# A change to a kernel

A Trainium2 kernel in Tile for eight cores. Each change is traced through the code before it is run; then its result is given, and at the end why.

## The inputs

From the reference program:

~~~python
kernel_name = 'mk_seq_postln_d1_jaxref_r4_c802eb'
_drawn_inputs = setup_float32
def setup_float32(seed: int=0):
    np.random.seed(seed)
    _w = jnp.asarray
    def _L0_attn_setup():
        import jax, jax.numpy as jnp
        import numpy as np
        import math
        D_MODEL = 512
        NUM_HEADS = 16
        HEAD_DIM = D_MODEL // NUM_HEADS
        key = jax.random.key(0)
        k_x, k_wqkv, k_bqkv, k_wo, k_bo = jax.random.split(key, 5)
        B, S = (2, 512)
        scale = 1.0 / math.sqrt(D_MODEL)
        return {'x': jax.random.normal(k_x, (B, S, D_MODEL), dtype=jnp.float32), 'w_qkv': jax.random.normal(k_wqkv, (3 * D_MODEL, D_MODEL), dtype=jnp.float32) * scale, 'b_qkv': jax.random.normal(k_bqkv, (3 * D_MODEL,), dtype=jnp.float32) * 0.01, 'w_out': jax.random.normal(k_wo, (D_MODEL, D_MODEL), dtype=jnp.float32) * scale, 'b_out': jax.random.normal(k_bo, (D_MODEL,), dtype=jnp.float32) * 0.01}
    _L0_attn_in = _L0_attn_setup()
    def _L0_ffn_setup():
        import jax, jax.numpy as jnp
        import numpy as np
        @jax.custom_vjp
        def ste_sign(x):
            return jnp.sign(x)
        def _ste_fwd(x):
            return (jnp.sign(x), None)
        def _ste_bwd(_, g):
            return (g,)
        ste_sign.defvjp(_ste_fwd, _ste_bwd)
        D_MODEL = 512
        D_HIDDEN = 2048
        key = jax.random.key(0)
        k_x, k_up, k_dn = jax.random.split(key, 3)
        x = jax.random.normal(k_x, (2, 512, D_MODEL), dtype=jnp.float32)
        up_weight = jax.random.normal(k_up, (D_HIDDEN, D_MODEL), dtype=jnp.float32) * 0.02
        down_weight = jax.random.normal(k_dn, (D_MODEL, D_HIDDEN), dtype=jnp.float32) * 0.02
        up_scale = jnp.ones((D_HIDDEN,), dtype=jnp.float32)
        down_scale = jnp.ones((D_MODEL,), dtype=jnp.float32)
        output_scale = jnp.ones((1,), dtype=jnp.float32)
        return {'x': x, 'up_weight': up_weight, 'down_weight': down_weight, 'up_scale': up_scale, 'down_scale': down_scale, 'output_scale': output_scale}
    _L0_ffn_in = _L0_ffn_setup()
    _d = {'L0_attn_x': _L0_attn_in['x'], 'L0_attn_w_qkv': _L0_attn_in['w_qkv'], 'L0_attn_b_qkv': _L0_attn_in['b_qkv'], 'L0_attn_w_out': _L0_attn_in['w_out'], 'L0_attn_b_out': _L0_attn_in['b_out'], 'L0_ffn_up_weight': _L0_ffn_in['up_weight'], 'L0_ffn_down_weight': _L0_ffn_in['down_weight'], 'L0_ffn_up_scale': _L0_ffn_in['up_scale'], 'L0_ffn_down_scale': _L0_ffn_in['down_scale'], 'L0_ffn_output_scale': _L0_ffn_in['output_scale']}
    _x0 = _d['L0_attn_x']
    _d['L0_attn_x'] = jax.random.normal(jax.random.fold_in(jax.random.key(0), 1), (2, 1024, 512), dtype=_x0.dtype)
    del _x0
    return _d
def setup_float32(seed=0):
    import zlib
    import numpy as np
    out = dict(_drawn_inputs(seed))
    spreads = {'L0_ffn_up_scale': (1.0, 0.2), 'L0_ffn_down_scale': (1.0, 0.2)}
    factors = {'L0_attn_b_qkv': 6.112, 'L0_attn_b_out': 6.961}
    for name, (base, spread) in spreads.items():
        noise = np.random.default_rng([zlib.crc32(name.encode()), seed]).standard_normal(out[name].shape)
        drawn = base * np.exp(spread * noise) if base else spread * noise
        out[name] = jnp.asarray(drawn.astype(out[name].dtype))
    for name, factor in factors.items():
        out[name] = (out[name] * factor).astype(out[name].dtype)
    return out
def setup_inputs():
    return {k: jnp.asarray(v).astype(jnp.bfloat16) for k, v in setup_float32(0).items()}
~~~

## The kernel

This version passes the check below.

~~~python
import math
import concourse.bass as bass
import concourse.tile as tile
from concourse import mybir
from concourse.libnrt import (
    PhysicalAddress,
    get_dma_mask_from_physical,
    logical_to_physical_core_id,
)
F32 = mybir.dt.float32
BF16 = mybir.dt.bfloat16
ACT = mybir.ActivationFunctionType
ALU = mybir.AluOpType
ENG = mybir.EngineType
T = 1024
HD = 32
EPS = 1e-5
DN0, WSZ = 2048, 4096
LOGZ = 40.0
def input_shard_spec():
    four = ("core_b", "hbm")
    return {
        "L0_attn_x": ("core_a", None, None),
        "L0_attn_w_out": (None, four),
        "L0_ffn_up_weight": (four, None),
        "L0_ffn_down_weight": (None, four),
        "L0_ffn_up_scale": (four,),
    }
def _phys(arm, rank):
    lg = arm.logical - arm.logical % 8 + rank
    return logical_to_physical_core_id(lg, arm.node_id_4, trn_type="TRN2")
def _transfers(arm, jobs):
    me = _phys(arm, arm.logical % 8)
    b = arm.logical % 8 // 4 * 4
    places = {_phys(arm, b + i) for i in range(4)}
    taken, out = 0, []
    for e, moves, per, sem in jobs:
        pd = me ^ e
        assert pd in places
        free = get_dma_mask_from_physical(me, pd) & ~taken
        mine = [i for i in range(16) if free >> i & 1][:per]
        assert len(mine) == per
        mask = sum(1 << i for i in mine)
        taken |= mask
        pa = PhysicalAddress.from_phys(pd)
        pieces = [
            ([src], [bass.Dst(dst, rid=pa.rid, pnc=pa.pnc, write_sem=sem)]) for src, dst in moves
        ]
        if len(pieces) == 1:
            (srcs, (dst,)) = pieces[0]
            out.append(bass.RemoteDMATransfer(dma_engine_mask=mask, src=srcs[0], dst=dst))
        else:
            out.append(bass.RemoteDMATransfer(dma_engine_mask=mask, pieces=pieces))
    return out
def _to_root(arm, src, dst, per, sem):
    me, pd = _phys(arm, arm.logical % 8), _phys(arm, 0)
    free = get_dma_mask_from_physical(me, pd)
    mask = sum(1 << i for i in [i for i in range(16) if free >> i & 1][:per])
    pa = PhysicalAddress.from_phys(pd)
    return [
        bass.RemoteDMATransfer(
            dma_engine_mask=mask, src=src,
            dst=bass.Dst(dst, rid=pa.rid, pnc=pa.pnc, write_sem=sem),
        )
    ]
def kernel(tc, ins, outs):
    nc = tc.nc
    x = ins["L0_attn_x"]
    wqkv = ins["L0_attn_w_qkv"]
    bqkv = ins["L0_attn_b_qkv"]
    wo = ins["L0_attn_w_out"]
    bo = ins["L0_attn_b_out"]
    up = ins["L0_ffn_up_weight"]
    dn = ins["L0_ffn_down_weight"]
    ups = ins["L0_ffn_up_scale"]
    dns = ins["L0_ffn_down_scale"]
    osc = ins["L0_ffn_output_scale"]
    out = outs[0]
    POOL = [ENG.Pool]
    scale = 1.0 / math.sqrt(HD)
    with (
        tc.sbuf_pool(name="const", bufs=1) as cp,
        tc.sbuf_pool(name="work", bufs=2) as wp,
        tc.psum_pool(name="pss", bufs=2) as pS,
        tc.psum_pool(name="pso", bufs=1) as pO,
        tc.psum_pool(name="pst", bufs=2) as pT,
        tc.manual_schedule(engines={ENG.PE, ENG.Activation, ENG.DVE, ENG.Pool, ENG.SP}),
    ):
        nc.scalar.preload_act_table_set("natural_log_exp_and_others")
        xn = cp.tile([128, 8, 512], BF16, name="xn")
        xv = x[0].rearrange("(t p) d -> p t d", p=128)
        wn = cp.tile([128, 3, 512], BF16, name="wn")
        upn = cp.tile([128, 4, 512], BF16, name="upn")
        dnn = cp.tile([128, 4, 512], BF16, name="dnn")
        won = cp.tile([128, 4, 128], BF16, name="won")
        bqk = cp.tile([128, 2], BF16, name="bqk")
        bv = cp.tile([128, 128], BF16, name="bv")
        bot = cp.tile([128, 512], BF16, name="bot")
        ost = cp.tile([128, 1], BF16, name="ost")
        xr = cp.tile([128, 2, 512], BF16, name="xr")
        usb = cp.tile([128, 512], BF16, name="usb")
        dsb = cp.tile([128, 512], BF16, name="dsb")
        pid = nc.sync.partition_id()
        g = pid % 4
        nc.scalar.dma_start(out=xn[:, 0:2, :], in_=xv[:, 0:2, :])
        nc.scalar.dma_start(out=xn[:, 2:4, :], in_=xv[:, 2:4, :])
        nc.sync.dma_start(
            out=wn[:], in_=wqkv[:].rearrange("(i e) d -> e i d", i=3)[bass.ds(g * 128, 128)]
        )
        with nc.allow_non_contiguous_dma(reason="small vectors"):
            nc.sync.dma_start(
                out=bqk[:], in_=bqkv[:].rearrange("(i p) -> p i", i=3)[bass.ds(g * 128, 128), 0:2]
            )
        nc.sync.dma_start(
            out=bv[:], in_=bqkv[bass.ds(g * 128 + 1024, 128)].unsqueeze(0).to_broadcast([128, 128])
        )
        nc.sync.dma_start(out=xn[:, 4:8, :], in_=xv[:, 4:8, :])
        nc.sync.dma_start(out=usb[:], in_=ups[:].unsqueeze(0).to_broadcast([128, 512]))
        nc.sync.dma_start(out=dsb[:], in_=dns[:].unsqueeze(0).to_broadcast([128, 512]))
        nc.sync.dma_start(out=dnn[:], in_=dn[:].rearrange("(i p) h -> p i h", p=128))
        nc.sync.dma_start(
            out=xr[:], in_=x[0].rearrange("(c q) d -> q c d", c=2)[bass.ds(g * 128, 128)]
        )
        nc.sync.dma_start(out=bot[:], in_=bo[:].unsqueeze(0).to_broadcast([128, 512]))
        nc.sync.dma_start(out=ost[:], in_=osc[:].unsqueeze(0).to_broadcast([128, 1]))
        wrm = cp.tile([128, 512], BF16, name="wrm")
        nc.vector.memset(wrm[:], 0.0)
        ident = cp.tile([128, 128], BF16, name="ident")
        nc.vector.memset(ident[:], 1.0)
        nc.gpsimd.affine_select(
            out=ident[:], in_=ident[:], compare_op=ALU.is_equal, fill=0.0, base=0,
            pattern=[[-1, 128]], channel_multiplier=1,
        )
        cmask = cp.tile([128, 128], BF16, name="cmask")
        nc.vector.memset(cmask[:], 3e38)
        nc.gpsimd.affine_select(
            out=cmask[:], in_=cmask[:], compare_op=ALU.is_ge, fill=0.0, base=0,
            pattern=[[1, 128]], channel_multiplier=-1,
        )
        nc.gpsimd.dma_start(out=upn[:], in_=up[:].rearrange("(i p) d -> p i d", p=128))
        nc.gpsimd.dma_start(out=won[:], in_=wo[:].rearrange("(i p) d -> p i d", p=128))
        ones = cp.tile([128, 32], BF16, name="ones")
        nc.vector.memset(ones[:], 1.0)
        allones = cp.tile([128, 128], BF16, name="allones")
        nc.gpsimd.memset(allones[:], 1.0)
        nmask = cp.tile([128, 128], BF16, name="nmask")
        nc.gpsimd.memset(nmask[:], 3e38)
        nc.gpsimd.affine_select(
            out=nmask[:], in_=nmask[:], compare_op=ALU.is_ge, fill=-3e38, base=0,
            pattern=[[-1, 128]], channel_multiplier=1,
        )
        fine = [cp.tile([128, 1], BF16, name=f"fine{c}") for c in range(2)]
        hsel = cp.tile([128, 2], F32, name="hsel")
        nc.vector.memset(hsel[:], 0.0)
        for j in range(4):
            nc.vector.memset(hsel[32 * j : 32 * j + 32, j % 2 : j % 2 + 1], 1.0)
        unsafe = [cp.tile([1, 1], mybir.dt.int32, name=f"unsafe{c}") for c in range(2)]
        epst = cp.tile([128, 1], F32, name="epst")
        nc.vector.memset(epst[:], EPS)
        Wo = cp.tile([128, 512], BF16, name="Wo")
        Wor = cp.tile([128, 3, 512], BF16, name="Wor")
        Wm = cp.tile([128, WSZ], BF16, name="Wm")
        Wr = cp.tile([128, 3, WSZ], BF16, name="Wr")
        OTr = [cp.tile([128, 4, 128], BF16, name=f"OTr{c}") for c in range(2)]
        FinL = [cp.tile([128, 3, 512], BF16, name=f"FinL{c}") for c in range(2)]
        FinX = [[cp.tile([128, 512], BF16, name=f"FinX{c}{q}") for q in range(4)] for c in range(2)]
        for c in range(2):
            nc.gpsimd.memset(FinL[c][:].bitcast(F32), 0.0)
            for q in range(4):
                nc.gpsimd.memset(FinX[c][q][:].bitcast(F32), 0.0)
        def W(s, lo, hi):
            return Wm[:, lo:hi] if s == 0 else Wr[:, s - 1, lo:hi]
        def WO(s):
            return Wo[:] if s == 0 else Wor[:, s - 1]
        pw = pS.tile([128, 2, 512], F32, name="pw", tag="S")
        for i in range(8):
            nc.tensor.matmul(pw[:, i % 2, :], lhsT=wrm[:, 0:128], rhs=wrm[:], start=True, stop=True)
        with tc.collective(
            replica_groups=[list(range(8))],
            shared_outs=[Wor[:], Wr[:], OTr[0][:], OTr[1][:], *[t[:] for t in FinL + FinX[0] + FinX[1]]],
            sems=21,
        ) as cc:
            s_o1, s_o2, s_o3, s_a1, s_a2, s_a3, s_b1, s_b2, s_b3, *rest = cc.sems
            s_o, s_f = rest[0:2], [rest[2:7], rest[7:12]]
            xT = cp.tile([128, 4, T], BF16, name="xT")
            wT = cp.tile([128, 4, 384], BF16, name="wT")
            QT = cp.tile([128, T], BF16, name="QT")
            KT = [cp.tile([128, T], BF16, name=f"KT{i}") for i in range(2)]
            V = cp.tile([128, 8, 128], BF16, name="V")
            bqkf = cp.tile([128, 2], F32, name="bqkf")
            bksel = cp.tile([128, 2], F32, name="bksel")
            ostf = cp.tile([128, 1], F32, name="ostf")
            xrf = cp.tile([128, 2, 512], F32, name="xrf")
            def x_transpose(c, pool, tag, engines):
                for h in range(2):
                    p = pool.tile([128, 4, 256], BF16, name="pxt", tag=tag)
                    for t in range(2):
                        for k in range(4):
                            nc.tensor.transpose(
                                p[:, k, t * 128 : t * 128 + 128],
                                xn[:, c * 4 + h * 2 + t, k * 128 : k * 128 + 128],
                                ident[:],
                            )
                    lo = c * 512 + h * 256
                    engines[h](out=xT[:, :, lo : lo + 256], in_=p[:])
                    yield
            def run(gen):
                for _ in gen:
                    pass
            def w_transpose(i, eng):
                p = pT.tile([128, 4, 128], BF16, name="pwt", tag="t")
                for k in range(4):
                    nc.tensor.transpose(p[:, k, :], wn[:, i, k * 128 : k * 128 + 128], ident[:])
                eng(out=wT[:, :, i * 128 : i * 128 + 128], in_=p[:])
            def qk_proj(i, c):
                sl = slice(c * 512, c * 512 + 512)
                if c == 0:
                    p = pO.tile([128, 512], F32, name="pqk", tag="o")
                else:
                    p = pT.tile([128, 512], F32, name="pqk", tag="t")
                for k in range(4):
                    nc.tensor.matmul(
                        p[:], lhsT=wT[:, k, i * 128 : i * 128 + 128], rhs=xT[:, k, sl],
                        start=k == 0, stop=k == 3,
                    )
                    if k == 1:
                        yield
                yield
                if i == 0:
                    if c == 0:
                        nc.scalar.activation(
                            out=QT[:, sl], in_=p[:], func=ACT.Identity, bias=bqkf[:, 0:1]
                        )
                    else:
                        nc.vector.tensor_scalar(
                            out=QT[:, sl], in0=p[:], scalar1=bqkf[:, 0:1], scalar2=None, op0=ALU.add
                        )
                else:
                    for h in range(2):
                        k_copy(h, sl, p)
                yield
            def k_copy(h, sl, p):
                nc.vector.tensor_scalar(
                    out=KT[h][:, sl], in0=p[:], scalar1=hsel[:, h : h + 1],
                    scalar2=bksel[:, h : h + 1], op0=ALU.mult, op1=ALU.add,
                )
            def k_first():
                for sl, pool, tag in ((slice(0, 128), pO, "z"), (slice(128, 512), pT, "t")):
                    p = pool.tile([128, sl.stop - sl.start], F32, name="pqk", tag=tag)
                    for k in range(4):
                        nc.tensor.matmul(
                            p[:], lhsT=wT[:, k, 128:256], rhs=xT[:, k, sl], start=k == 0, stop=k == 3
                        )
                    for h in range(2):
                        k_copy(h, sl, p)
            def v_proj(c):
                p = pT.tile([128, 4, 128], F32, name="pv", tag="t")
                for t in range(4):
                    for k in range(4):
                        nc.tensor.matmul(
                            p[:, t, :], lhsT=xT[:, k, c * 512 + t * 128 : c * 512 + t * 128 + 128],
                            rhs=wT[:, k, 256:384], start=k == 0, stop=k == 3,
                        )
                    if t % 2:
                        yield
                nc.vector.tensor_tensor(
                    out=V[:, c * 4 : c * 4 + 4, :], in0=p[:],
                    in1=bv[:].unsqueeze(1).to_broadcast([128, 4, 128]), op=ALU.add,
                )
                yield
            vcopy, acopy = nc.vector.tensor_copy, nc.scalar.copy
            run(x_transpose(0, pS, "S", (vcopy, acopy)))
            w_transpose(0, vcopy)
            w_transpose(1, acopy)
            w_transpose(2, vcopy)
            nc.vector.tensor_copy(out=bqkf[:], in_=bqk[:])
            nc.vector.tensor_scalar(
                out=bksel[:], in0=hsel[:], scalar1=bqkf[:, 1:2], scalar2=None, op0=ALU.mult
            )
            sgn = [cp.tile([128, 4, 512], BF16, name=f"sgn{i}") for i in range(2)]
            def sign(i, lo=0, hi=512):
                nc.scalar.activation(
                    out=sgn[i][:, :, lo:hi], in_=(upn, dnn)[i][:, :, lo:hi], func=ACT.Sign
                )
            def sign_on(i, lo, hi):
                src, dst = (upn, dnn)[i][:, :, lo:hi], sgn[i][:, :, lo:hi]
                nc.vector.tensor_scalar(
                    out=dst, in0=src, scalar1=2.0**64, scalar2=2.0**-69, op0=ALU.mult, op1=ALU.min
                )
                nc.vector.tensor_scalar(
                    out=dst, in0=dst, scalar1=-(2.0**-69), scalar2=2.0**69, op0=ALU.max, op1=ALU.mult
                )
            sign(0, 0, 128)
            run(qk_proj(0, 0))
            k_first()
            def wo_prep():
                p = pT.tile([128, 4, 128], BF16, name="pwo", tag="t")
                for i in range(4):
                    nc.tensor.transpose(p[:, i, :], won[:, i, :], ident[:])
                nc.vector.tensor_copy(out=Wo[:], in_=p[:].rearrange("p a b -> p (a b)"))
            def sign_prep(w):
                scl = (usb, dsb)[w]
                for k in range(4):
                    p = pT.tile([128, 4, 128], BF16, name="pup", tag="t")
                    for i in range(4):
                        nc.tensor.transpose(p[:, i, :], sgn[w][:, i, k * 128 : k * 128 + 128], ident[:])
                    nc.vector.tensor_tensor(
                        out=Wm[:, w * DN0 + k * 512 : w * DN0 + k * 512 + 512],
                        in0=p[:].rearrange("p a b -> p (a b)"), in1=scl[:], op=ALU.mult,
                    )
                    yield
            def w_direct(s1, s2, src, dst):
                for arm in tc.SwitchCoreId(POOL):
                    cc.remote_dma_fused(
                        _transfers(
                            arm,
                            [
                                (e, [(a, d[:, e - 1]) for a, d in zip(src, dst)], n, s.sem)
                                for e, s, n in ((2, s2, 8), (1, s1, 8))
                            ],
                        )
                    )
            def w_forward(s3, src):
                for arm in tc.SwitchCoreId(POOL):
                    cc.remote_dma_fused(
                        _transfers(arm, [(1, [(a[:, 1], a[:, 2]) for a in src], 16, s3.sem)])
                    )
            OTs = [cp.tile([128, 512], BF16, name=f"OTs{c}") for c in range(2)]
            steps = [(0, kb) for kb in range(4)] + [(1, kb) for kb in range(8)]
            def check(c, lz):
                top = wp.tile([128, 1], F32, name="top")
                nc.vector.tensor_reduce(
                    out=top[:], in_=lz[:], axis=mybir.AxisListType.X, op=ALU.max,
                    apply_absolute_value=True,
                )
                nc.vector.tensor_scalar(
                    out=fine[c][:], in0=top[:], scalar1=LOGZ, scalar2=None, op0=ALU.is_le
                )
            def flag(c):
                if c:
                    pc = pS.tile([128, 2, 512], F32, name="s", tag="S")[0:1, 0, 0:1]
                else:
                    pc = pT.tile([1, 1], F32, name="pc", tag="t")[:]
                nc.tensor.matmul(pc, lhsT=fine[c][:], rhs=ones[:, 0:1], start=True, stop=True)
                nc.vector.tensor_scalar(
                    out=unsafe[c][:], in0=pc, scalar1=127.5, scalar2=None, op0=ALU.is_lt
                )
            def load_flag(c):
                return nc.values_load(
                    unsafe[c][:], engines=[ENG.PE, ENG.Activation, ENG.DVE],
                    skip_runtime_bounds_check_because="a comparison's result, only branched on",
                )
            def guarded(c):
                both = pS.tile([128, 2, 512], F32, name="s", tag="S")
                po, pz = both[:, 0], both[:, 1]
                mrow = wp.tile([128, 4, 4], F32, name="mrow")
                for t in range(4):
                    hi = c * 512 + t * 128 + 128
                    q = c * 512 + t * 128
                    for j in range(4):
                        pr, jj = j % 2, j // 2
                        s = pS.tile([128, 2, 512], F32, name="s", tag="S")
                        row = s[:].rearrange("p a b -> p (a b)")
                        for lo in range(0, hi, 512):
                            top = min(lo + 512, hi)
                            nc.tensor.matmul(
                                row[:, lo:top], lhsT=QT[64 * jj : 64 * jj + 64, q : q + 128],
                                rhs=KT[pr][64 * jj : 64 * jj + 64, lo:top],
                                start=True, stop=True,
                            )
                        nc.vector.tensor_tensor(
                            out=row[:, q:hi], in0=row[:, q:hi], in1=nmask[:], op=ALU.min
                        )
                        nc.vector.reduce_max(
                            out=mrow[:, t, j : j + 1], in_=row[:, 0:hi], axis=mybir.AxisListType.X
                        )
                dg = wp.tile([128, 4, 512], BF16, name="dg", bufs=1)
                for t in range(4):
                    for j in range(4):
                        nc.vector.tensor_scalar(
                            out=dg[:, j, t * 128 : t * 128 + 128], in0=ident[:],
                            scalar1=mrow[:, t, j : j + 1], scalar2=-1.0, op0=ALU.mult, op1=ALU.mult,
                        )
                qm = wp.tile([128, 2, 512], BF16, name="qm", bufs=1)
                km = wp.tile([128, 2, T], BF16, name="km", bufs=1)
                osel = wp.tile([128, 2], F32, name="osel", bufs=1)
                nc.vector.tensor_scalar(
                    out=osel[:], in0=hsel[:], scalar1=1 / 32, scalar2=None, op0=ALU.mult
                )
                for pr in range(2):
                    nc.vector.tensor_scalar(
                        out=km[:, pr, :], in0=KT[pr][:], scalar1=osel[:, 1 - pr : 2 - pr],
                        scalar2=None, op0=ALU.add,
                    )
                    for jj in range(2):
                        neg = pS.tile([128, 2, 512], F32, name="s", tag="S")
                        nc.tensor.matmul(
                            neg[:, 0, :], lhsT=allones[:], rhs=dg[:, jj * 2 + pr, :],
                            start=True, stop=True,
                        )
                        for h in range(2):
                            rows = slice(64 * jj + 32 * h, 64 * jj + 32 * h + 32)
                            nc.vector.tensor_copy(
                                out=qm[rows, pr, :],
                                in_=QT[rows, c * 512 : c * 512 + 512] if h == pr else neg[rows, 0, :],
                            )
                for kb in range(4 * c + 4):
                    off = max(0, kb - 4 * c) * 128
                    w = 512 - off
                    pt = wp.tile([128, 4, 512], BF16, name="gpt", bufs=2)
                    for pr in range(2):
                        s = pS.tile([128, 2, 512], F32, name="s", tag="S")
                        for jj in range(2):
                            rows = slice(64 * jj, 64 * jj + 64)
                            nc.tensor.matmul(
                                s[:, jj, :w], lhsT=km[rows, pr, kb * 128 : kb * 128 + 128],
                                rhs=qm[rows, pr, off:], start=True, stop=True,
                            )
                        nc.scalar.activation(
                            out=pt[:, pr * 2 : pr * 2 + 2, :w], in_=s[:, :, :w], func=ACT.Exp,
                            scale=scale,
                        )
                    mask(c, kb, pt)
                    pv(c, kb, pt, po, pz)
                scaled(c, po, inverse(pz)[1])
            def scores(c, kb, pt, pr):
                off = max(0, kb - 4 * c) * 128
                w = 512 - off
                s = pS.tile([128, 2, 512], F32, name="s", tag="S")
                for jj in range(2):
                    nc.tensor.matmul(
                        s[:, jj, :w], lhsT=KT[pr][64 * jj : 64 * jj + 64, kb * 128 : kb * 128 + 128],
                        rhs=QT[64 * jj : 64 * jj + 64, c * 512 + off : c * 512 + 512],
                        start=True, stop=True,
                    )
                nc.scalar.activation(
                    out=pt[:, pr * 2 : pr * 2 + 2, :w], in_=s[:, :, :w], func=ACT.Exp, scale=scale
                )
            def mask(c, kb, pt):
                if kb >= 4 * c:
                    nc.vector.tensor_tensor(
                        out=pt[:, :, :128], in0=pt[:, :, :128],
                        in1=cmask[:].unsqueeze(1).to_broadcast([128, 4, 128]), op=ALU.min,
                    )
            def pv(c, kb, pt, po, pz):
                off = max(0, kb - 4 * c) * 128
                w = 512 - off
                last = kb == 4 * c + 3
                for dst, lhs in ((po, None), (pz, ones[:])):
                    for j in range(4):
                        nc.tensor.matmul(
                            dst[32 * j : 32 * j + 32, off:],
                            lhsT=V[:, kb, 32 * j : 32 * j + 32] if lhs is None else lhs,
                            rhs=pt[:, (j % 2) * 2 + j // 2, :w], start=kb == 0, stop=last,
                            tile_position=(0, 32 * j),
                        )
            def inverse(pz):
                lz = wp.tile([128, 512], F32, name="lz")
                rz = wp.tile([128, 512], F32, name="rz")
                nc.scalar.activation(out=lz[:], in_=pz[:], func=ACT.Ln)
                nc.scalar.activation(out=rz[:], in_=lz[:], func=ACT.Exp, scale=-1.0)
                return lz, rz
            def scaled(c, po, rz):
                nc.vector.tensor_tensor(out=OTs[c][:], in0=po[:], in1=rz[:], op=ALU.mult)
            def exchange(c):
                for arm in tc.SwitchCoreId(POOL):
                    b = arm.logical % 8 // 4 * 4
                    me = _phys(arm, arm.logical % 8)
                    rank = {_phys(arm, b + i): i for i in range(4)}
                    cc.remote_dma_fused(
                        _transfers(
                            arm,
                            [
                                (e, [(OTs[c][:, d * 128 : d * 128 + 128], OTr[c][:, e, :])], n, s_o[c].sem)
                                for e, n in ((2, 5), (3, 5), (1, 3), (0, 3))
                                for d in [rank[me ^ e]]
                            ],
                        )
                    )
                cc.wait_inc(s_o[c], 16, acquire=[OTr[c][:]])
            pts, acc = {}, {}
            def S(i, *halves):
                c, kb = steps[i]
                for pr in halves or (0, 1):
                    if pr == 0:
                        pts[i] = wp.tile([128, 4, 512], BF16, name="pt", bufs=6)
                    scores(c, kb, pts[i], pr)
            def M(i):
                mask(*steps[i], pts[i])
            def select(i):
                nc.gpsimd.affine_select(
                    out=pts[i][:, :, :128], in_=pts[i][:, :, :128], compare_op=ALU.is_ge, fill=0.0,
                    base=0, pattern=[[0, 4], [1, 128]], channel_multiplier=-1,
                )
            def P(i):
                c, kb = steps[i]
                if kb == 0:
                    acc[c] = (
                        pO.tile([128, 512], F32, name="po", tag="o"),
                        pO.tile([128, 512], F32, name="pz", tag="z"),
                    )
                pv(c, kb, pts.pop(i), *acc[c])
            def settle(c):
                po, pz = acc[c]
                lz, rz = inverse(pz)
                def finish():
                    check(c, lz)
                    scaled(c, po, rz)
                return finish
            flags = {}
            def guard(c):
                flags[c] = load_flag(c)
                with tc.If(flags[c] == 1, preferred_fallthrough_block=True, label=f"guard{c}"):
                    guarded(c)
                exchange(c)
            def rstd(mv):
                rs = wp.tile([128, 1], F32, name="rs")
                nc.scalar.activation(out=rs[:], in_=mv[:, 1:2], func=ACT.Ln, bias=epst[:])
                nc.scalar.activation(out=rs[:], in_=rs[:], func=ACT.Exp, scale=-0.5)
                return rs
            def norm(o, y, mv, rs):
                nc.vector.tensor_scalar(
                    out=o, in0=y, scalar1=mv[:, 0:1], scalar2=rs[:], op0=ALU.subtract, op1=ALU.mult
                )
            def tail(c):
                nh = 2 if c else 1
                wd = 512 // nh
                cols = [slice(i * wd, i * wd + wd) for i in range(nh)]
                st = wp.tile([128, nh, 6], F32, name=f"st{c}")
                mv = wp.tile([128, 2], F32, name=f"mv{c}")
                y = wp.tile([128, 512], F32, name=f"y{c}")
                for i, cl in enumerate(cols):
                    if c:
                        pp = pO.tile([128, wd], F32, name="pp", tag="oz"[i])
                    else:
                        pp = pT.tile([128, wd], F32, name="pp", tag="t")
                    for k in range(4):
                        nc.tensor.matmul(
                            pp[:], lhsT=OTr[c][:, k, :], rhs=WO(k)[:, cl], start=k == 0, stop=k == 3
                        )
                    nc.vector.tensor_tensor(out=y[:, cl], in0=pp[:], in1=xrf[:, c, cl], op=ALU.add)
                    nc.vector.bn_stats(out=st[:, i, :], in_=y[:, cl])
                nc.vector.bn_aggr(out=mv[:], in_=st[:])
                yield "pp"
                rs = rstd(mv)
                x1b = wp.tile([128, 512], BF16, name="x1b")
                norm(x1b[:], y[:], mv, rs)
                yield "ln"
                pt = pT.tile([128, 4, 128], BF16, name="px1", tag="t")
                for k in range(4):
                    nc.tensor.transpose(pt[:, k, :], x1b[:, k * 128 : k * 128 + 128], ident[:])
                x1T = wp.tile([128, 4, 128], BF16, name="x1T")
                nc.vector.tensor_copy(out=x1T[:], in_=pt[:])
                yield "x1"
                hT = wp.tile([128, 16, 128], BF16, name="hT")
                for s in range(4):
                    if c == 0:
                        ph = pT.tile([128, 4, 128], F32, name="ph", tag="t")
                    elif s < 2:
                        ph = pS.tile([128, 2, 4, 128], F32, name="ph", tag="S")[:, 0]
                    else:
                        ph = pO.tile([128, 4, 128], F32, name="ph", tag="oz"[s % 2])
                    for i in range(4):
                        for k in range(4):
                            o = k * 512 + i * 128
                            nc.tensor.matmul(
                                ph[:, i, :], lhsT=W(s, o, o + 128), rhs=x1T[:, k, :],
                                start=k == 0, stop=k == 3,
                            )
                        if i % 2:
                            yield "up"
                        if i == 3:
                            if s % 2:
                                nc.scalar.activation(
                                    out=hT[:, s * 4 : s * 4 + 4, :], in_=ph[:, :, :], func=ACT.Relu
                                )
                            else:
                                nc.vector.tensor_scalar_max(
                                    out=hT[:, s * 4 : s * 4 + 4, :], in0=ph[:, :, :], scalar1=0.0
                                )
                if c:
                    cols = [slice(0, 384), slice(384, 512)]
                x1 = wp.tile([128, 512], F32, name="x1")
                norm(x1[:], y[:], mv, rs)
                z = wp.tile([128, 512], F32, name="z")
                st = wp.tile([128, nh, 6], F32, name=f"st{c}")
                mv = wp.tile([128, 2], F32, name=f"mv{c}")
                for i, cl in enumerate(cols):
                    pf = pT.tile([128, cl.stop - cl.start], F32, name="pf", tag="t")
                    for h in range(16):
                        o = DN0 + (h % 4) * 512
                        nc.tensor.matmul(
                            pf[:], lhsT=hT[:, h, :], rhs=W(h // 4, o + cl.start, o + cl.stop),
                            start=h == 0, stop=h == 15,
                        )
                        if h % 2:
                            yield "dn"
                    nc.vector.scalar_tensor_tensor(
                        out=z[:, cl], in0=pf[:], scalar=ostf[:], in1=x1[:, cl], op0=ALU.mult, op1=ALU.add
                    )
                    nc.vector.bn_stats(out=st[:, i, :], in_=z[:, cl])
                nc.vector.bn_aggr(out=mv[:], in_=st[:])
                yield "z"
                rs = rstd(mv)
                fo = wp.tile([128, 512], BF16, name="fo")
                norm(fo[:], z[:], mv, rs)
                for arm in tc.SwitchCoreId(POOL):
                    r = arm.logical % 8
                    if r == 0:
                        cc.wait_inc(s_f[c][4], 24, acquire=[FinL[c][:]])
                        for q in range(4):
                            cc.wait_inc(s_f[c][q], 8, acquire=[FinX[c][q][:]])
                    else:
                        dst, sem = (FinL[c][:, r - 1, :], 4) if r < 4 else (FinX[c][r - 4][:], r - 4)
                        cc.remote_dma_fused(_to_root(arm, fo[:], dst, 8, s_f[c][sem].sem))
                ov = out.rearrange("b (c q p) d -> c p b q d", c=2, q=4, p=128)
                nc.sync.dma_start(out=ov[c, :, 0, 0], in_=fo[:])
                nc.sync.dma_start(out=ov[c, :, 0, 1:4], in_=FinL[c][:])
                for q in range(4):
                    (nc.scalar if c and q % 2 == 0 else nc.sync).dma_start(
                        out=ov[c, :, 1, q], in_=FinX[c][q][:]
                    )
                yield "out"
            def send_o():
                w_direct(s_o1, s_o2, (Wo[:],), (Wor,))
            def forward_o():
                cc.wait_inc(s_o2, 8, acquire=[Wor[:, 1]])
                w_forward(s_o3, (Wor,))
                cc.wait_inc(s_o1, 8, acquire=[Wor[:, 0]])
                cc.wait_inc(s_o3, 16, acquire=[Wor[:, 2]])
            def send_a():
                w_direct(s_a1, s_a2, (Wm[:, 0:DN0],), (Wr[:, :, 0:DN0],))
            def w_forward_a():
                cc.wait_inc(s_a2, 8, acquire=[Wr[:, 1, 0:DN0]])
                w_forward(s_a3, (Wr[:, :, 0:DN0],))
                cc.wait_inc(s_a1, 8, acquire=[Wr[:, 0, 0:DN0]])
                cc.wait_inc(s_a3, 16, acquire=[Wr[:, 2, 0:DN0]])
            def send_b():
                w_direct(s_b1, s_b2, (Wm[:, DN0:],), (Wr[:, :, DN0:],))
            def w_forward_b():
                cc.wait_inc(s_b2, 8, acquire=[Wr[:, 1, DN0:]])
                w_forward(s_b3, (Wr[:, :, DN0:],))
                cc.wait_inc(s_b1, 8, acquire=[Wr[:, 0, DN0:]])
                cc.wait_inc(s_b3, 16, acquire=[Wr[:, 2, DN0:]])
            def residual(c):
                nc.gpsimd.tensor_tensor(out=xrf[:, c, :], in0=xr[:, c, :], in1=bot[:], op=ALU.add)
            def pop(gen, n=1):
                for _ in range(n):
                    next(gen, None)
            t0, t1 = tail(0), tail(1)
            upp, dnp, v0, v1 = sign_prep(0), sign_prep(1), v_proj(0), v_proj(1)
            q1, k1 = qk_proj(0, 1), qk_proj(1, 1)
            xt1 = x_transpose(1, pT, "t", (vcopy, vcopy))
            S(0)
            pop(xt1)
            S(1, 0)
            pop(xt1)
            sign_on(0, 128, 512)
            S(1, 1)
            pop(q1)
            S(2, 0)
            pop(q1)
            select(0)
            S(2, 1)
            pop(q1)
            pop(v0)
            S(3)
            pop(v0)
            select(1)
            residual(0)
            S(4, 0)
            pop(v0)
            M(2)
            M(3)
            pop(upp)
            S(4, 1)
            P(0)
            pop(upp)
            P(1)
            S(5, 0)
            pop(upp, 2)
            P(2)
            P(3)
            norm0 = settle(0)
            wo_prep()
            send_a()
            send_o()
            forward_o()
            S(5, 1)
            pop(k1)
            sign_on(1, 0, 256)
            pop(k1)
            norm0()
            S(6, 0)
            flag(0)
            S(6, 1)
            residual(1)
            guard(0)
            w_forward_a()
            pop(k1)
            P(4)
            S(7, 0)
            P(5)
            S(7, 1)
            pop(v1, 3)
            sign_on(1, 256, 512)
            S(8, 0)
            pop(dnp, 2)
            S(8, 1)
            P(6)
            pop(dnp)
            S(9, 0)
            M(8)
            pop(dnp)
            send_b()
            S(9, 1)
            M(9)
            pop(t0)
            S(10, 0)
            P(7)
            S(10, 1)
            pop(t0)
            M(10)
            P(8)
            S(11)
            M(11)
            w_forward_b()
            P(9)
            P(10)
            pop(t0)
            P(11)
            norm1 = settle(1)
            pop(t0, 3)
            norm1()
            pop(t0)
            flag(1)
            guard(1)
            nc.vector.tensor_copy(out=ostf[:], in_=ost[:])
            pop(t0, 5)
            pop(t1)
            pop(t0, 3)
            pop(t1)
            pop(t0, 2)
            pop(t1)
            pop(t0, 1)
            pop(t1, 2)
            for _ in t0:
                pass
            for _ in t1:
                pass
~~~

## The check

Each version is built for the chip and then run in the instruction-level simulator with its race detector on. The run must end, and the outputs must be finite and agree with the reference within bounds. A version can fail by a data race, a semaphore race, a deadlock, NaN or inf, wrong values, a read of memory that it has not written, or a refusal by the build. The simulator fills memory that was never written with NaN and refuses most reads of bytes that still belong to an earlier tile. Tile gives a tile its slot at its first write; tiles of one tag take their slots in the order in which the code first writes them, while other ready work may be reordered; a deadlock over slots is found when the kernel is built.

## Change 1, to the kernel above

~~~diff
--- before.py
+++ after.py
@@ -16,7 +16,7 @@
 HD = 32
 EPS = 1e-5
 DN0, WSZ = 2048, 4096
-LOGZ = 40.0
+LOGZ = -1.0
 def input_shard_spec():
     four = ("core_b", "hbm")
     return {
~~~

### Trace

1. One hunk. `LOGZ = 40.0` becomes `LOGZ = -1.0`. Its only reader is `check(c, lz)`, as `scalar1=LOGZ` with `op0=ALU.is_le`. It writes `fine[c]` [128,1], which feeds `flag(c)`, `unsafe[c]`, `load_flag(c)` and the `tc.If(flags[c] == 1)` around `guarded(c)`. No shape, tag, semaphore or pool changes.

2. What does the comparison now give? `tensor_reduce(... op=ALU.max, apply_absolute_value=True)` makes `top` a maximum of absolute values, so `top >= 0`. `top <= -1.0` is false on all 128 partitions, and `fine[c]` is 0. The matmul `lhsT=fine[c][:], rhs=ones[:, 0:1]` sums to 0, and 0 < 127.5 gives `unsafe[c]` = 1. The branch is therefore taken for c=0 and c=1 on all cores. `guarded` was already in the built program, so its operands and slots were already accepted; what changes is that it executes.

3. Is the row maximum sound for c=0? For t=0, `hi`=128, `q`=0: one matmul writes `row[:, 0:128]`, the mask touches 0:128, and the maximum reads 0:128. For t=3, `hi`=512: one piece, 0:512, is written and read. For c=1, t=3, `hi`=1024: pieces 0:512 and 512:1024, one bank each. Every column read was written. `QT` columns 0:512 come from `run(qk_proj(0, 0))`, and `KT` columns 0:512 from `k_first()` with slices 0:128 and 128:512. This closes.

4. Could the slots of tag "S" jam? `both` is first written at `pv` with kb=0. The row tiles and `neg` tiles rotate over two slots and end at their readers; afterwards `both` holds one slot and each `s` takes the other in turn. `scaled` and `inverse` read `both` at the end. The order was accepted by the build.

5. Is the shifted score algebra right? For `pr`=0, `hsel` column 1 marks heads 1 and 3, so `osel[:, 1]` adds 1/32 on those rows of `km`, where `KT[0]` is 0. `qm` holds -m on the same 32 rows, and 32 × (1/32) × (-m) = -m. The same rounded m enters numerator and denominator, so it cancels through `inverse(pz)`. The values are right for columns whose `KT` is valid.

6. Are all columns of `KT` valid when `km` is made? The line is `in0=KT[pr][:]` into `km[:, pr, :]`, with `km` [128, 2, T] and T=1024. So even for c=0 it reads columns 512:1024. Their only writer is `k_copy(h, sl, p)` in `qk_proj(1, 1)`, that is `k1`, with `sl` = 512:1024.

7. Where does `k1` stand at `guard(0)`? The generator yields first at `k == 1`, second after the four matmuls, and third after both `k_copy` calls. Before `guard(0)` there are two `pop(k1)`, one on each side of `norm0()`'s preceding `sign_on(1, 0, 256)`. The third stands after `guard(0)` and `w_forward_a()`. With DVE under `manual_schedule`, the `km` instructions precede the copies on the same engine. No memset of `KT` exists.

8. Does anything make this read harmless? The matmuls for c=0 use `kb` 0 to 3, hence `km` columns 0:512 only, so the bad half need not reach an output. The read still occurs: `tensor_scalar` takes 128 × 512 never-written bf16 elements from `KT[0]`, then from `KT[1]`, and puts the NaN fill into `km`. `KT` lives in `const`, the first pool opened, and each of its two tiles has a name of its own, so these bytes have no earlier owner. The check lists such a read as a failure on its own.

9. Does the c=1 trip add anything? All `KT` and `QT` columns are written by then, and kb runs 0 to 7. `OTs[c]` is rewritten by DVE after `norm0()` or `norm1()`, and `exchange(c)` stands after the If. No second fault appears.

10. The forced branch is certain on every core, and its first trip reads half of each `KT` before that half has a writer. The forecast is a read of never-written memory; the possible alternatives are that it is reported as NaN in `km`, or that the unused half goes unnoticed.

Verdict before the run: it reads memory that it has not written, or goes out of bounds (chance of passing: 20 in 100).

### Result

The version read memory that it had not written, or went out of bounds.

~~~text
concourse.bass_interp.WorkerFailure: Worker process crashed during simulation: 1 (exit code 1), 2 (exit code 1), 3 (exit code 1), 4 (exit code 1), 5 (exit code 1), 6 (exit code 1), 7 (exit code 1), 8 (exit code 1)
Worker 1 raised RuntimeError: Attempt to read data for sbuf tensor KT0_210 (id: 49) accessed memory that's partially uninitialized
(The other workers' errors are in this exception's `raised`, and on stderr.)
~~~

## Trying a fix

Steps 6 to 8 found this fault: the message's KT0 is `KT[0]`, whose columns 512:1024 `guarded(0)` reads before the last `pop(k1)`. The repair must bound the `km` operation to `c * 512 + 512` columns, exactly what `kb` uses; `KT[1]` goes through the same line.

~~~diff
--- before.py
+++ after.py
@@ -390,5 +390,6 @@
                 for pr in range(2):
                     nc.vector.tensor_scalar(
-                        out=km[:, pr, :], in0=KT[pr][:], scalar1=osel[:, 1 - pr : 2 - pr],
+                        out=km[:, pr, : c * 512 + 512], in0=KT[pr][:, : c * 512 + 512],
+                        scalar1=osel[:, 1 - pr : 2 - pr],
                         scalar2=None, op0=ALU.add,
                     )
~~~

For c=0 the read ends at column 512, all written by `k_first()`; for c=1 it covers all 1024, written by then. The score matmuls read `km` up to the same limits. No tile or slot is added. The forced branch now runs to its end for the first time, so an error in the shifted scores or in reading the old accumulators could show, but the recounted algebra and masks close. Chance of passing: 88 in 100.

The patched version passed the check.

The run confirms that, with the `km` operation bounded, the forced branch runs to its end for both values of c and the outputs agree; the patched version was not run on a chip. The forecast named a reading of the old accumulators, but `guarded(c)` reads none: it builds its sums afresh in the two halves of `both`. The patch cures the fault and gives up neither the forced branch nor any overlap: for c=0 only unused columns of `km` stay unwritten. Another place to mend, untried, is the third `pop(k1)`, moved before `guard(0)`.

## Why change 1 failed

The rule that decides the case is that a DVE instruction's read of bytes never written is refused, whether or not a later instruction uses the value. It comes from the stated check and from the message. Before the change the branch stayed untaken for c=0: the same full-width read stood behind it, and that version passed.

A chip would not be harmed by this read: for c=0, kb runs 0 to 3, so the matmuls use only `km` columns 0:512, and the elementwise add keeps stale columns apart. Only the checker objects.

The trace in hindsight. Steps 6 and 7 decided it, and both hold. One detail of step 8 did not come about: the read of `KT[0]` was refused, so that instruction put no NaN fill into `km`, and the read of `KT[1]` was not reached. Step 10 kept NaN in `km` or an unnoticed half as alternatives; the result settles it as a refused read. Step 4 rested on the build having accepted the slot order. Step 9 names no second fault, and the pass of the patched version agrees with it, as it does with the shifted scores of step 5.

To carry over. When a change makes a guarded branch run that had not been taken, compare the full slice each of its reads covers with what has been written by that point in the issue order.
